# A change to a kernel

A Trainium2 kernel in raw Bass. Each change is traced through the code before it is run; then its result is given, and at the end why.

## The inputs

From the reference program:

~~~python
kernel_name = 'mk_gnn_resnorm_d1_gnn_r32_7b1ed2'
~~~

The reference program's inputs, by name, type and shape:

~~~text
x: float32 [50000, 160]
src: int32 [50000]
dst: int32 [50000]
edge_attr_16: float32 [50000, 16]
edge_attr_4: float32 [50000, 4]
node_vec1: float32 [50000, 1]
L0_gnn_Wfc1: float32 [16, 64]
L0_gnn_Wfc2: float32 [64, 192]
L0_gnn_Wsc0: float32 [64, 64]
L0_gnn_Wsc1: float32 [32, 32]
L0_gnn_Wl1_0: float32 [64, 64]
L0_gnn_Wl1_1: float32 [32, 32]
L0_gnn_Wl2_s: float32 [96, 64]
L0_gnn_Wl2_v: float32 [96, 32]
L0_gnn_Wa: float32 [96, 1]
~~~

## The kernel

This version passes the check below. Parts that the changes do not touch are left out, as marked.

~~~python
from contextlib import ExitStack
import concourse.bass as bass
from concourse import mybir
P = 128
F32 = mybir.dt.float32
I32 = mybir.dt.int32
ALU = mybir.AluOpType
ACT = mybir.ActivationFunctionType
AX_X = mybir.AxisListType.X
MUL0, MUL1 = 64, 32
VEC = 3 * MUL1
D = MUL0 + VEC
FC_IN, FC_H = 16, 64
HID = MUL0 + MUL1
BLOCK = 8
PAIRS = BLOCK // 2
GROUP = 4
RING = 4
REST = 6
EPS = 1e-5
XW = 1 + D
QX = XW
GW = XW + MUL1
GATE, CNT, LABEL = 0, 1 + D, 2 + D
SW = 2 + D
AW = 3 + D
WP = 96
WINDOW = 2 * WP
Y_C = 1 + D
YW = Y_C + 1 + MUL0
W_H = 0
W_W = W_H + PAIRS * P
W_E0 = W_W + 4 * P
W_E1 = W_E0 + P
W_Y0 = W_E1 + P
W_YB = W_Y0 + 2 * (1 + MUL0)
W_Y1 = W_YB + 2 * MUL1
W_S0 = W_Y1 + VEC + 1 + MUL0
W_S1 = W_S0 + 2 * MUL0
WC = W_S1 + VEC
def gnn_kernel(nc, table, src_t, dst_t, dst_rows, sh_t, ea_t, weights, out):
    NP = table.shape[0]
    T = src_t.shape[1]
    NB = T // BLOCK
    NQ = T // 2
    NG = NP // (P * GROUP)
    NT = NP // P
    EP = T * P
    BASE = EP + WINDOW
    ROWS = NP + P
    FILL = max(f for f in range(1, 9) if ROWS // P % f == 0)
    CH = 4
    assert NB > 2 and NG // RING > 2 and NG % 2 == 0 and T <= 512 and NT < CH * P
    inv8, inv32 = MUL0 ** -0.5, MUL1 ** -0.5
    inv96 = HID ** -0.5
    inv_fc = FC_H ** -0.5
    rows = nc.dram_tensor("rows", [BASE + ROWS, AW], F32, kind="Internal").ap()
    starts_dram = nc.dram_tensor("starts_dram", [CH * P], F32, kind="Internal").ap()
    with ExitStack() as ctx:
        def sb(name, shape, dt=F32):
            return ctx.enter_context(nc.sbuf_tensor(name, shape, dt))
        def sem(name):
            return ctx.enter_context(nc.semaphore(name))
        ps = ctx.enter_context(nc.psum_tensor("ps", [P, 8, 512], F32))
        wt = sb("wt", [P, WC])
        wy = sb("wy", [P, W_S1 + VEC - W_Y0])
        ident = sb("ident", [P, P])
        later_mask = sb("later_mask", [P, P])
        column = sb("column", [P, P])
        ones = sb("ones", [P, P])
        tile_base = sb("tile_base", [P, NT])
        srcs = sb("srcs", [P, T], I32)
        dsts_i = sb("dsts_i", [P, T], I32)
        dsts = sb("dsts", [P, T])
        shs = sb("shs", [P, T, 4])
        eas = sb("eas", [P, NB, P])
        zeros = sb("zeros", [P, FILL, AW])
        pads = sb("pads", [WP, 2, AW])
        heads_i = sb("heads_i", [1, T], I32)
        heads = sb("heads", [1, T])
        bound = sb("bound", [P, CH])
        seq = sb("seq", [P, 2, T], I32)
        greater = sb("greater", [P, T])
        wrong = sb("wrong", [P, 1])
        below = sb("below", [P, CH, T])
        tiles_below = sb("tiles_below", [P, CH])
        at_tile = sb("at_tile", [P, CH])
        at_tile_i = sb("at_tile_i", [P, CH], I32)
        picked = sb("picked", [P, CH, P], I32)
        picked_below = sb("picked_below", [P, CH, P])
        in_tile = sb("in_tile", [P, CH])
        starts = sb("starts", [P, CH])
        start_row = sb("start_row", [1, CH * P])
        node_base = sb("node_base", [1, NT])
        widths = sb("widths", [1, NT])
        widest = sb("widest", [1, 1])
        general = sb("general", [1, 1])
        general_i = sb("general_i", [1, 1], I32)
        moved_start = sb("moved_start", [1, NT])
        start_i = sb("start_i", [1, NT], I32)
        g_msg = sb("g_msg", [P, AW])
        g_dst = sb("g_dst", [P, P], I32)
        g_same = sb("g_same", [P, P])
        g_junk = sb("g_junk", [P, P])
        g_later = sb("g_later", [P, 1])
        g_spare = sb("g_spare", [P, 1])
        g_moved = sb("g_moved", [P, 1])
        g_row = sb("g_row", [P, 1], I32)
        g_sum = sb("g_sum", [P, AW])
        g_label = sb("g_label", [P, ROWS // P])
        src_now = sb("src_now", [P, BLOCK], I32)
        gat = sb("gat", [P, BLOCK, GW])
        sha = sb("sha", [P, PAIRS, 2, 4])
        x0 = sb("x0", [P, 2, 2, MUL0])
        qprod = sb("qprod", [P, 2, MUL1, 3])
        t_sb = sb("t_sb", [P, 2, 3, P])
        h_sb = sb("h_sb", [P, 2, P])
        e_sb = sb("e_sb", [P, 2, 3, P])
        mid = sb("mid", [P, 2, 4, P])
        z = sb("z", [P, 2, 2, 1 + D])
        msg = sb("msg", [P, BLOCK, AW])
        xin = sb("xin", [P, RING, GROUP, XW])
        win = sb("win", [WP, RING, GROUP, 2, AW])
        xa0 = sb("xa0", [P, 2, GROUP, MUL0])
        xa1 = sb("xa1", [P, 2, GROUP, VEC])
        lab = sb("lab", [WP, 2, GROUP, 2])
        hot = sb("hot", [WP, 2, GROUP, 2, P])
        agg = sb("agg", [P, 2, GROUP, D])
        xt0 = sb("xt0", [P, 2, GROUP // 2, P])
        xt1 = sb("xt1", [VEC, 2, GROUP, P])
        pre = sb("pre", [P, 2, GROUP, D])
        res = sb("res", [P, RING, GROUP, D])
        fin = sb("fin", [P, RING, GROUP, D])
        cnt = sb("cnt", [P, 2, GROUP])
        rcnt = sb("rcnt", [P, 2, GROUP])
        ra = sb("ra", [P, 2, GROUP])
        rr = sb("rr", [P, 2, GROUP])
        coef = sb("coef", [P, 2, GROUP])
        stats = sb("stats", [P, RING, GROUP, 6])
# ... lines 140 to 151 left out
        wrong_ps = ps[0:1, 7, 0:1]
        g_ps = ps[:, 7, 0:SW]
        xt0_ps = ps[:, 0, 0:GROUP // 2 * P].rearrange("p (k e) -> p k e", e=P)
        xt1_ps = ps[0:VEC, 1, :].rearrange("p (k e) -> p k e", k=GROUP)
        agg_ps = [ps[:, n:n + 2, :].rearrange("p c (k e) -> p (c k) e", k=2) for n in (2, 6)]
        sc0_ps = ps[:, 4:6, 0:2 * MUL0]
        sc1_ps = ps[:, 4:6, 2 * MUL0:2 * D]
# ... lines 159 to 164 left out
        consts_ready = sem("consts_ready")
        iotas_set = sem("iotas_set")
        iotas_ready = sem("iotas_ready")
        table_ready = sem("table_ready")
# ... lines 169 to 230 left out
        win_in = [sem(f"win_in{b}") for b in range(RING)]
        xa_ready = sem("xa_ready")
        lab_ready = sem("lab_ready")
        hot_ready = sem("hot_ready")
# ... lines 235 to 255 left out
        def edge_steps(engine, step, between={}):
# ... lines 257 to 268 left out
        def alive(i, j, behind):
            return not isinstance(i, int) or 0 <= PAIRS * i + j - behind < NQ
        def has(i, j, behind):
            return not isinstance(i, int) or PAIRS * i + j - behind >= 0
        def done(i, j, behind=0):
            return PAIRS * i + (j - behind + 1)
        def node_steps(engine, step):
            for g in range(2 * RING):
                step(g // RING, g % RING)
            with engine.Fori(2, NG // RING) as i:
                for b in range(RING):
                    step(i, b)
            for g in range(NG // RING * RING, NG + 8):
                step(g // RING, g % RING)
        def group_alive(i, b, behind):
            return not isinstance(i, int) or 0 <= RING * i + b - behind < NG
        def group_has(i, b, behind):
            return not isinstance(i, int) or RING * i + b - behind >= 0
        def groups(i, b, behind=0):
            return RING * i + (b - behind + 1)
        def tile_rows(ap, i, b, n=1):
            first = (RING * i + b) * (P * GROUP)
            return ap[bass.ds(first, n * P * GROUP), :].rearrange("(k p) w -> p k w", p=P)
        @block.sync
        def _(sp):
            first = slice(0, 2 * BLOCK * 4), slice(0, 2 * P)
            rest = slice(2 * BLOCK * 4, T * 4)
            sh_all = shs[:].rearrange("p t m -> p (t m)")
            ea_all = eas[:].rearrange("p b e -> p (b e)")
            sp.dma_start(srcs[:], src_t).then_inc(srcs_in, 16)
            sp.dma_start(wt[:], weights).then_inc(weights_in, 16)
            sp.dma_start(ea_all[:, first[1]], ea_t[:, first[1]]).then_inc(weights_in, 16)
            sp.dma_start(sh_all[:, first[0]], sh_t[:, first[0]]).then_inc(tables_in, 16)
            sp.dma_start(dsts_i[:], dst_t).then_inc(tables_in, 16)
            with nc.allow_non_contiguous_dma("one number of each tile of edges, once"):
                sp.dma_start(heads_i[:].unsqueeze(2),
                             dst_rows[0:EP].rearrange("(o t p) -> o t p", o=1, p=P)[:, :, 0:1]
                             ).then_inc(order_in, 16)
            for n in range(2):
                sp.dma_start(seq[:, n, :], dst_rows[n:n + EP].rearrange("(p k) -> p k", p=P)
                             ).then_inc(order_in, 16)
            sp.wait_ge(gathered[BLOCK - 1], 16)
            sp.dma_start(sh_all[:, rest], sh_t[:, rest]).then_inc(rest_in, 16)
            for n in range(REST):
                part = slice((2 + (NB - 2) * n // REST) * P, (2 + (NB - 2) * (n + 1) // REST) * P)
                sp.dma_start(ea_all[:, part], ea_t[:, part]).then_inc(rest_in, 16)
            sp.wait_ge(pads_ready, 1)
            sp.dma_start(rows[EP:BASE, :].rearrange("(p c) w -> p (c w)", c=2),
                         pads[:].rearrange("p c w -> p (c w)")).then_inc(pads_out, 16)
            def store_messages(i):
                for half in range(2):
                    sp.wait_ge(msg_ready, PAIRS * i + (2 * half + 2))
                    sp.dma_start(
                        rows[bass.ds(i * (BLOCK * P) + half * (4 * P), 4 * P), :].rearrange(
                            "(p n) w -> p (n w)", n=4),
                        msg[:, 4 * half:4 * half + 4, :].rearrange("p n w -> p (n w)")
                    ).then_inc(messages_out[half], 16)
            store_messages(0)
            sp.wait_ge(starts_ready, 1)
            with nc.allow_non_contiguous_dma("one number of each tile of nodes, once"):
                sp.dma_start(starts_dram.rearrange("(c p o) -> p c o", p=P, o=1),
                             starts[:].unsqueeze(2)).then_inc(starts_out, 16)
            sp.wait_ge(starts_out, 16)
            sp.dma_start(start_row[:], starts_dram.rearrange("(o n) -> o n", o=1)
# ... lines 333 to 342 left out
            with sp.If(is_general != 0):
                sp.wait_ge(zeros_set, 2)
                own = rows[BASE:BASE + ROWS, :].rearrange("(p r) w -> p r w", p=P)
                sp.dma_start(own.rearrange("p (r c) w -> p r (c w)", c=FILL),
                             zeros[:].rearrange("p c w -> p (c w)").unsqueeze(1).broadcast_to(
                                 [P, ROWS // P // FILL, FILL * AW])).then_inc(g_zeroed, 16)
                sp.wait_ge(g_zeroed, 16)
                with nc.allow_non_contiguous_dma("labels, in the general path"):
                    sp.dma_start(own[:, :, LABEL:AW], g_label[:].unsqueeze(2)
                                 ).then_inc(g_labelled, 16)
                sp.wait_ge(g_labelled, 16)
                def load_tile(t):
                    sp.dma_start(g_msg[:], rows[bass.ds(t * P, P), :]).then_inc(g_loaded, 16)
                    sp.dma_start(g_dst[:], dst_rows[bass.ds(t * P, P)].partition_broadcast(P)
                                 ).then_inc(g_loaded, 16)
                load_tile(0)
                with sp.Fori(1, T) as t:
                    sp.wait_ge(g_added, 16 * t)
                    load_tile(t)
                sp.wait_ge(g_added, 16 * T)
            def step(i, b):
                if group_alive(i, b, 0):
                    _, firsts = nc.values_load_multi_w_load_instructions(
                        start_i[0:1, bass.ds((RING * i + b) * GROUP, GROUP)],
                        engines=[mybir.EngineType.SP], min_val=0, max_val=BASE + NP - P,
                        skip_runtime_bounds_check_because="a start is a count of edges, or the first "
                        "of a tile's own rows")
                    if group_has(i, b, RING):
                        sp.wait_ge(agg_done, groups(i, b, RING))
                    for k, first in enumerate(firsts):
                        sp.dma_start(win[:, b, k].rearrange("p c w -> p (c w)"),
                                     rows[bass.ds(first, WINDOW), :].rearrange(
                                         "(p c) w -> p (c w)", c=2)).then_inc(win_in[b], 16)
                    if group_has(i, b, RING):
                        sp.wait_ge(pre_ready, groups(i, b, RING))
                        sp.wait_ge(ra_ready, groups(i, b, RING))
                        sp.dma_start(xin[:, b], tile_rows(table, i, b)).then_inc(x_in[b], 16)
                if b % 2 == 1 and group_alive(i, b, 8):
                    sp.wait_ge(fin_ready, groups(i, b, 8))
                    sp.dma_start(tile_rows(out, i, b - 9, 2),
                                 fin[:, b - 1:b + 1].rearrange("p g k w -> p (g k) w")
                                 ).then_inc(stored[b // 2], 16)
            node_steps(sp, step)
            for h in range(2):
                sp.wait_ge(stored[h], 16 * ((NG // 2 + 1 - h) // 2))
        @block.gpsimd
        def _(pool):
            nc.gpsimd.memset(ident[:], 0.0).then_inc(consts_set, 1)
            nc.gpsimd.memset(msg[:, :, CNT], 1.0).then_inc(consts_ready, 1)
            nc.gpsimd.memset(ones[:], 1.0).then_inc(consts_ready, 1)
            nc.gpsimd.memset(eps[:], EPS).then_inc(consts_ready, 1)
            pool.wait_ge(consts_set, 1)
            nc.gpsimd.affine_select(out=ident[:], in_=ident[:], compare_op=ALU.not_equal, fill=1.0,
                                    base=0, pattern=[[-1, P]], channel_multiplier=1
                                    ).then_inc(consts_ready, 1)
            pool.wait_ge(srcs_in, 16)
            def more_constants():
                for ap, pattern, base, mult in (
                        (column, [[1, P]], 0, 0), (tile_base, [[P, NT]], 0, 0),
                        (bound, [[P * P, CH]], 0, P), (node_base, [[P, NT]], BASE, 0),
                        (g_label, [[1, ROWS // P]], 0, ROWS // P), (g_spare, [[0, 1]], NP, 1)):
                    nc.gpsimd.iota(ap[:].bitcast(I32), pattern=pattern, base=base,
                                   channel_multiplier=mult).then_inc(iotas_set, 1)
                nc.gpsimd.memset(pads[:], 0.0).then_inc(pads_set, 1)
                nc.gpsimd.memset(later_mask[:], 1.0).then_inc(pads_set, 1)
                pool.wait_ge(pads_set, 2)
                nc.gpsimd.memset(pads[:, :, LABEL], -1.0).then_inc(pads_ready, 1)
                nc.gpsimd.affine_select(out=later_mask[:], in_=later_mask[:],
                                        compare_op=ALU.is_gt, fill=0.0, base=0,
                                        pattern=[[1, P]], channel_multiplier=-1
                                        ).then_inc(mask_ready, 1)
            def step(i, j):
                if not alive(i, j, 0):
                    return
                if j % 2 == 0:
                    for n in range(4):
                        if has(i, j, PAIRS):
                            pool.wait_ge(gathered[2 * j + n], 16 * i)
                    nc.gpsimd.tensor_copy(src_now[:, 2 * j:2 * j + 4],
                                          srcs[:, bass.ds(i * BLOCK + 2 * j, 4)]
                                          ).then_inc(src_ready, 1)
                    pool.wait_ge(src_ready, 2 * i + (j // 2 + 1))
                if has(i, j, PAIRS):
                    pool.wait_ge(t_ready, done(i, j, PAIRS))
                pool.sem_inc(gather_go, 1)
                for n in (2 * j, 2 * j + 1):
                    pool.indirect_dma_start(
                        out=gat[:, n, 0:XW], out_offset=None, in_=table,
                        in_offset=bass.IndirectOffsetOnAxis(ap=src_now[:, n:n + 1], axis=0)
                    ).then_inc(gathered[n], 16)
            def find_windows():
                pool.wait_ge(at_tile_i_ready, 1)
                for c in range(CH):
                    pool.indirect_dma_start(
                        out=picked[:, c, :], out_offset=None,
                        in_=dst_rows.rearrange("(t p) -> t p", p=P),
                        in_offset=bass.IndirectOffsetOnAxis(ap=at_tile_i[:, c:c + 1], axis=0)
                    ).then_inc(picked_in, 16)
            edge_steps(pool, step, {(0, 1): more_constants, (1, 3): find_windows})
            pool.wait_ge(prepared, 1)
            with pool.If(pool.value_load(general_i[0:1, 0:1], min_val=0, max_val=1) != 0):
                with pool.Fori(0, T) as t:
                    pool.wait_ge(g_sum_ready, t + 1)
                    pool.wait_ge(g_row_ready, t + 1)
                    pool.sem_inc(g_scatter_go, 1)
                    pool.indirect_dma_start(
                        out=rows, out_offset=bass.IndirectOffsetOnAxis(ap=g_row[:, 0:1], axis=0),
                        in_=g_sum[:], in_offset=None, compute_op=ALU.add).then_inc(g_added, 16)
            def step(i, b):
                b0, b3 = b % 2, (b - 3) % 2
                if group_alive(i, b, 0):
                    pool.wait_ge(x_in[b], 16 * (i + 1))
                    if group_has(i, b, 2):
                        pool.wait_ge(xt_ready, groups(i, b, 2))
                    for xa, n, w in ((xa0, 1, MUL0), (xa1, 1 + MUL0, VEC)):
                        last = nc.gpsimd.tensor_tensor(
                            xa[:, b0], xin[:, b, :, n:n + w],
                            xin[:, b, :, 0:1].broadcast_to([P, GROUP, w]), ALU.mult)
                    last.then_inc(xa_ready, 1)
                    pool.wait_ge(win_in[b], 16 * GROUP * (i + 1))
                    if group_has(i, b, 2):
                        pool.wait_ge(hot_ready, groups(i, b, 2))
                    nc.gpsimd.tensor_tensor(
                        lab[:, b0], win[:, b, :, :, LABEL],
                        tile_base[0:WP, bass.ds((RING * i + b) * GROUP, GROUP)].unsqueeze(2)
                        .broadcast_to([WP, GROUP, 2]), ALU.subtract).then_inc(lab_ready, 1)
                if group_alive(i, b, 3):
                    slot = (b - 3) % RING
                    pool.wait_ge(agg_ready, groups(i, b, 3))
                    pool.wait_ge(pre_ready, groups(i, b, 3))
                    if group_has(i, b, 3 + RING):
                        pool.wait_ge(fin_ready, groups(i, b, 3 + RING))
                    nc.gpsimd.tensor_tensor(res[:, slot], agg[:, b3], pre[:, b3], ALU.add
                                            ).then_inc(res_ready, 1)
            node_steps(pool, step)
        @block.tensor
        def _(pe):
            pe.wait_ge(weights_in, 32)
            pe.wait_ge(consts_ready, 4)
            pe.wait_ge(wy_ready, 5)
            def step(i, j):
                b0, b1, b2 = j % 2, (j - 1) % 2, (j - 2) % 2
                if alive(i, j, 0):
                    if has(i, j, 1):
                        pe.wait_ge(t_out, done(i, j, 1))
                    pe.wait_ge(q_ready, done(i, j))
                    nc.tensor.transpose(t_ps[:, 0, :],
                                        x0[:, b0].rearrange("p s w -> p (s w)"), ident[:])
                    for s in range(2):
                        last = nc.tensor.transpose(t_ps[:, 1 + s, :],
                                                   gat[:, 2 * j + s, 1 + MUL0:GW], ident[:])
                    last.then_inc(t_ready, 1)
                    if has(i, j, 1):
                        pe.wait_ge(h_out, done(i, j, 1))
                    nc.tensor.matmul(h_ps, wt[:, W_H + j * P:W_H + (j + 1) * P],
                                     eas[:, i, :] if isinstance(i, int)
                                     else eas[:, bass.ds(i, 1), :].squeeze(1),
                                     start=True, stop=True).then_inc(h_ready, 1)
                if alive(i, j, 1):
                    pe.wait_ge(t_out, done(i, j, 1))
                    if has(i, j, 2):
                        pe.wait_ge(e_out, done(i, j, 2))
                    nc.tensor.matmul(e_ps[:, 0, :], wt[:, W_E0:W_E0 + P], t_sb[:, b1, 0, :],
                                     start=True, stop=True)
                    nc.tensor.matmul(e_ps[:, 1:3, :].rearrange("p s e -> p (s e)"),
# ... lines 508 to 513 left out
                    for c in range(4):
                        w = W_W + c * P
                        last = nc.tensor.matmul(w_ps[:, c, :], wt[:, w:w + P], h_sb[:, b1, :],
                                                start=True, stop=True)
                    last.then_inc(w_ready, 1)
                if alive(i, j, 2):
                    pe.wait_ge(mid_ready, done(i, j, 2))
# ... lines 521 to 526 left out
                    for s in range(2):
                        last = nc.tensor.matmul(y_ps[:, s, 1 + MUL0:YW], mid[:, b2, 2 + s, :],
                                                wy[:, W_Y1 - W_Y0:W_S0 - W_Y0],
                                                start=True, stop=True)
                    last.then_inc(y_ready, 1)
            def spread_heads():
                pe.wait_ge(heads_ready, 1)
                nc.tensor.matmul(heads_ps, ones[0:1, :], heads[:], start=True,
                                 stop=True).then_inc(heads_spread, 1)
                pe.wait_ge(wrong_ready, 1)
                nc.tensor.matmul(wrong_ps, wrong[:], ones[:, 0:1], start=True,
                                 stop=True).then_inc(wrong_summed, 1)
            def wait_rest():
                pe.wait_ge(rest_in, 16 + 16 * REST)
            edge_steps(pe, step, {(0, 2): spread_heads, (1, 3): wait_rest})
            pe.wait_ge(prepared, 1)
            with pe.If(pe.value_load(general_i[0:1, 0:1], min_val=0, max_val=1) != 0):
                with pe.Fori(0, T) as t:
                    pe.wait_ge(g_same_ready, t + 1)
                    nc.tensor.matmul(g_ps, g_same[:], g_msg[:, 0:SW], start=True,
                                     stop=True).then_inc(g_summed, 1)
            def step(i, b):
                if group_alive(i, b, 0):
# ... lines 550 to 552 left out
                    for k in range(GROUP // 2):
                        nc.tensor.transpose(xt0_ps[:, k, :],
                                            xa0[:, b % 2, 2 * k:2 * k + 2, :].rearrange(
                                                "p k w -> p (k w)"), ident[:])
                    for k in range(GROUP):
                        last = nc.tensor.transpose(xt1_ps[:, k, :], xa1[:, b % 2, k, :],
                                                   ident[:])
                    last.then_inc(xt_ready, 1)
                if group_alive(i, b, 1):
                    b1 = (b - 1) % 2
                    pe.wait_ge(hot_ready, groups(i, b, 1))
                    if group_has(i, b, 3):
                        pe.wait_ge(agg_ready, groups(i, b, 3))
                    for k in range(GROUP):
                        for c in range(2):
                            last = nc.tensor.matmul(agg_ps[b1][:, k, 0:SW], hot[:, b1, k, c, :],
                                                    win[:, (b - 1) % RING, k, c, 0:SW],
                                                    start=c == 0, stop=c == 1)
                    last.then_inc(agg_done, 1)
                    pe.wait_ge(xt_out, groups(i, b, 1))
                    if group_has(i, b, 2):
                        pe.wait_ge(pre_ready, groups(i, b, 2))
                    for k in range(GROUP // 2):
                        nc.tensor.matmul(sc0_ps[:, k, :], xt0[:, b1, k, :],
                                         wy[:, W_S0 - W_Y0:W_S1 - W_Y0], start=True, stop=True)
                    for k in range(GROUP):
                        last = nc.tensor.matmul(
                            sc1_ps[:, k // 2, k % 2 * VEC:k % 2 * VEC + VEC], xt1[:, b1, k, :],
                            wy[0:VEC, W_S1 - W_Y0:WC - W_Y0], start=True, stop=True)
                    last.then_inc(sc_ready, 1)
            pe.wait_ge(msg_ready, NQ)
            node_steps(pe, step)
        @block.scalar
        def _(act):
            act.wait_ge(consts_ready, 4)
            nc.scalar.activation(std[:, 0, 0:1], eps[:], ACT.Silu).then_inc(table_ready, 1)
            def step(i, j):
                b0, b1, b2 = j % 2, (j - 1) % 2, (j - 2) % 2
                if alive(i, j, 0):
                    act.wait_ge(t_ready, done(i, j))
# ... lines 593 to 602 left out
                if alive(i, j, 1):
                    act.wait_ge(e_ready, done(i, j, 1))
                    if has(i, j, 3):
                        act.wait_ge(mid_ready, done(i, j, 3))
                    nc.scalar.activation(e_sb[:, b1].rearrange("p c e -> p (c e)"),
                                         e_ps.rearrange("p c e -> p (c e)"),
                                         ACT.Copy).then_inc(e_out, 1)
# ... lines 610 to 616 left out
            def step(i, b):
# ... lines 618 to 636 left out
                if group_alive(i, b, 2):
# ... lines 638 to 640 left out
                    for k in range(GROUP):
                        last = nc.scalar.activation(agg[:, b0, k, :], agg_ps[b0][:, k, 1:1 + D],
                                                    ACT.Copy, scale=coef[:, b0, k:k + 1])
                    last.then_inc(agg_ready, 1)
                if group_alive(i, b, 5):
                    act.wait_ge(shift_ready, groups(i, b, 5))
                    if past % 2 == 0 and group_has(i, b, 5 + RING):
                        act.wait_ge(stored[past // 2], 16 * (i + (b - 5 - past) // RING))
                    for k in range(GROUP):
                        last = nc.scalar.activation(fin[:, past, k, :], res[:, past, k, :],
                                                    ACT.Identity, bias=shift[:, past, k:k + 1],
                                                    scale=rstd[:, past, k:k + 1])
                    last.then_inc(fin_ready, 1)
            node_steps(act, step)
        @block.vector
        def _(dve):
# ... lines 657 to 672 left out
            def at(i, j):
                return bass.ds(i * BLOCK + 2 * j, 2)
            def step(i, j):
# ... lines 676 to 703 left out
                if alive(i, j, 2):
# ... lines 705 to 708 left out
                    nc.vector.tensor_tensor(mid[:, b0, 0:2, :], w_ps[:, 0:2, :],
                                            e_sb[:, b0, 0:1, :].broadcast_to([P, 2, P]),
                                            ALU.mult)
                    nc.vector.tensor_tensor(mid[:, b0, 2:4, :], w_ps[:, 2:4, :],
                                            e_sb[:, b0, 1:3, :], ALU.mult
                                            ).then_inc(mid_ready, 1)
                if alive(i, j, 3):
# ... lines 716 to 718 left out
                    nc.vector.tensor_tensor(
                        z[:, b1, :, 1 + MUL0:].rearrange("p s (v m) -> p s v m", m=3),
                        yb_ps.unsqueeze(3).broadcast_to([P, 2, MUL1, 3]),
                        sha[:, j3, :, 1:4].unsqueeze(2).broadcast_to([P, 2, MUL1, 3]),
                        ALU.mult).then_inc(zb_ready, 1)
                if alive(i, j, 3):
# ... lines 725 to 728 left out
                if alive(i, j, 3):
                    dve.wait_ge(zb_ready, done(i, j, 3))
                    dve.wait_ge(zc_ready, done(i, j, 3))
                    for s in range(2):
                        last = nc.vector.scalar_tensor_tensor(
                            out=msg[:, 2 * j3 + s, 0:1 + D], in0=y_ps[:, s, 0:Y_C],
                            scalar=sha[:, j3, s, 0:1], in1=z[:, b1, s, :],
                            op0=ALU.mult, op1=ALU.add)
                    last.then_inc(msg_ready, 1)
            def prepare_order():
                dve.wait_ge(order_in, 48)
                nc.vector.tensor_copy(heads[:], heads_i[:]).then_inc(heads_ready, 1)
                nc.vector.tensor_tensor(greater[:], seq[:, 0, :], seq[:, 1, :],
                                        ALU.is_gt).then_inc(greater_ready, 1)
                dve.wait_ge(iotas_set, 6)
                for ap in (column, tile_base, bound, node_base, g_label, g_spare):
                    nc.vector.tensor_copy(ap[:], ap[:].bitcast(I32)).then_inc(iotas_ready, 1)
                dve.wait_ge(greater_ready, 1)
                nc.vector.tensor_reduce(wrong[:], greater[:], AX_X, ALU.add
                                        ).then_inc(wrong_ready, 1)
            def prepare_tiles():
                dve.wait_ge(heads_spread, 1)
                dve.wait_ge(iotas_ready, 6)
                for c in range(CH):
                    last = nc.vector.tensor_scalar(below[:, c, :], heads_ps, bound[:, c:c + 1],
                                                   None, ALU.is_lt)
                last.then_inc(below_ready, 1)
                dve.wait_ge(below_ready, 1)
                nc.vector.tensor_reduce(tiles_below[:], below[:], AX_X, ALU.add
# ... lines 758 to 763 left out
            def clear():
                nc.vector.memset(zeros[:], 0.0).then_inc(zeros_set, 1)
                nc.vector.memset(g_sum[:], 0.0).then_inc(zeros_set, 1)
            def prepare_starts():
                dve.wait_ge(rest_in, 16 + 16 * REST)
                dve.wait_ge(picked_in, 16 * CH)
                nc.vector.tensor_tensor(picked_below[:], picked[:],
                                        bound[:].unsqueeze(2).broadcast_to([P, CH, P]),
                                        ALU.is_lt).then_inc(picked_below_ready, 1)
                dve.wait_ge(picked_below_ready, 1)
# ... lines 774 to 779 left out
            def prepare_flag():
                dve.wait_ge(starts_in, 16)
                nc.vector.tensor_tensor(widths[:], start_row[:, 1:NT + 1], start_row[:, 0:NT],
                                        ALU.subtract).then_inc(widths_ready, 1)
                dve.wait_ge(widths_ready, 1)
                nc.vector.tensor_reduce(widest[:], widths[:], AX_X, ALU.max
# ... lines 786 to 795 left out
                nc.vector.tensor_tensor(moved_start[:], node_base[:], start_row[:, 0:NT],
                                        ALU.subtract).then_inc(moved_start_ready, 1)
                dve.wait_ge(general_ready, 1)
                nc.vector.tensor_copy(general_i[:], general[:])
# ... lines 800 to 807 left out
            with dve.If(dve.value_load(general_i[0:1, 0:1], min_val=0, max_val=1) != 0):
                dve.wait_ge(mask_ready, 1)
                dve.wait_ge(zeros_set, 2)
                with dve.Fori(0, T) as t:
                    dve.wait_ge(g_loaded, 32 * t + 32)
                    nc.vector.tensor_scalar(g_same[:], g_dst[:], g_msg[:, LABEL:AW], None,
                                            ALU.is_equal).then_inc(g_same_ready, 1)
                    nc.vector.tensor_tensor(g_moved[:], g_spare[:], g_msg[:, LABEL:AW],
                                            ALU.subtract).then_inc(g_spare_ready, 1)
                    dve.wait_ge(g_same_ready, t + 1)
                    nc.vector.tensor_tensor(g_junk[:], g_same[:], later_mask[:], ALU.mult
# ... lines 819 to 830 left out
                    dve.wait_ge(g_summed, t + 1)
                    nc.vector.tensor_copy(g_sum[:, 0:SW], g_ps).then_inc(g_sum_ready, 1)
            def step(i, b):
                b0, past = b % 2, (b - 5) % RING
                if group_alive(i, b, 2):
# ... lines 836 to 843 left out
                    for sc, n, w in ((sc0_ps, 0, MUL0), (sc1_ps, MUL0, VEC)):
                        last = nc.vector.tensor_tensor(
                            pre[:, b0, :, n:n + w].rearrange("p (c k) w -> p c k w", k=2),
                            sc.rearrange("p c (k w) -> p c k w", k=2),
                            xin[:, slot, :, 1 + n:1 + n + w].rearrange(
                                "p (c k) w -> p c k w", k=2), ALU.add)
                    last.then_inc(pre_ready, 1)
                    dve.wait_ge(cnt_ready, g)
                    nc.vector.reciprocal(rcnt[:, b0], cnt[:, b0]).then_inc(rcnt_ready, 1)
# ... lines 853 to 869 left out
                if group_alive(i, b, 2):
                    dve.wait_ge(rr_ready, g)
                    nc.vector.tensor_tensor(coef[:, b0], rr[:, b0], agg_ps[b0][:, :, GATE],
                                            ALU.mult).then_inc(coef_ready, 1)
                if group_alive(i, b, 4):
                    nc.vector.bn_stats(stats[:, b, 3, :], res[:, b, 3, :]
                                       ).then_inc(stats_ready, 1)
                if group_alive(i, b, 0):
                    dve.wait_ge(lab_ready, groups(i, b))
                    if group_has(i, b, 2):
                        dve.wait_ge(agg_done, groups(i, b, 2))
                    nc.vector.tensor_tensor(
                        hot[:, b0].rearrange("p k c e -> p (k c) e"),
                        column[0:WP, :].unsqueeze(1).broadcast_to([WP, 2 * GROUP, P]),
                        lab[:, b0].rearrange("p k c -> p (k c)").unsqueeze(2)
                        .broadcast_to([WP, 2 * GROUP, P]), ALU.is_equal).then_inc(hot_ready, 1)
                if group_alive(i, b, 5):
                    dve.wait_ge(std_ready, groups(i, b, 5))
                    if group_has(i, b, 5 + RING):
                        dve.wait_ge(fin_ready, groups(i, b, 5 + RING))
                    nc.vector.reciprocal(rstd[:, past], std[:, past]).then_inc(rstd_ready, 1)
                if group_alive(i, b, 4):
                    dve.wait_ge(stats_ready, groups(i, b, 4))
                    dve.sem_inc(aggr_go, 1)
                    for k in range(GROUP):
                        last = nc.vector.bn_aggr(mv[:, b, k, :], stats[:, b, k, :])
                    last.then_inc(mv_ready, 1)
                if group_alive(i, b, 5):
                    dve.wait_ge(rstd_ready, groups(i, b, 5))
# ... lines 899 to 903 left out
def pack_weights(np, Wfc1, Wfc2, Wsc0, Wsc1, Wl1_0, Wl1_1, Wl2_s, Wl2_v, Wa):
# ... lines 905 to 910 left out
    for s in range(2):
        half = slice(s * MUL0, (s + 1) * MUL0)
        rows = slice(s * FC_H, (s + 1) * FC_H)
        for c in range(2):
            col = W_W + c * P + s * MUL0
            w[rows, col:col + MUL0] = Wfc2[:, c * MUL0:(c + 1) * MUL0]
        col = W_W + (2 + s) * P
        for m in range(3):
            w[rows, col + m:col + VEC:3] = Wfc2[:, P:P + MUL1]
        w[rows, col + VEC:col + P] = Wfc2[:, P + MUL1:]
        w[half, W_E0 + s * MUL0:W_E0 + (s + 1) * MUL0] = Wl1_0
        w[half, W_S0 + s * MUL0:W_S0 + (s + 1) * MUL0] = Wsc0
# ... lines 923 to 933 left out
def kernel(x, src, dst, edge_attr_16, edge_attr_4, node_vec1, **weights):
# ... lines 935 to 940 left out
    N, E = x.shape[0], src.shape[0]
    NP = (N // (2 * GROUP * P) + 1) * 2 * GROUP * P
    T = -(-E // (BLOCK * P)) * BLOCK
    EP = T * P
    def rows(v, n, fill=0):
        return np.concatenate([v, np.full((n - v.shape[0],) + v.shape[1:], fill, v.dtype)])
    def tiles(v):
        v = v.reshape(T // 4, P, 4, -1).transpose(1, 0, 2, 3)
        return np.ascontiguousarray(v).reshape(P, -1)
# ... lines 950 to 962 left out
    args = [nc.dram_tensor(name, v.shape, mybir.dt.from_np(v.dtype), kind="ExternalInput").ap()
            for name, v in arrays.items()]
    out = nc.dram_tensor("out", (NP, D), F32, kind="ExternalOutput").ap()
# ... lines 966 to 969 left out
~~~

## The check

Each version is built for the chip and then run in the instruction-level simulator with its race detector on. The run must end, and the outputs must be finite and agree with the reference within bounds. A version can fail by a data race, a semaphore race, a deadlock, NaN or inf, wrong values, a read of memory that it has not written, or a refusal by the build. The simulator fills memory that was never written with NaN and refuses most reads of bytes that still belong to an earlier tile. The race detector takes semaphore waits and drains, with what follows from them, as order. Queue order serves between TensorE's matmuls and transposes, except in the row-tile case below; on another engine it does not order a compute instruction's write after an earlier compute instruction's read, whatever the distance. It also counts as data races, when nothing orders them, two engines on one PSUM bank and 32-partition quadrant, reads included; two matmuls from different row tiles of one tiling mode into one bank and quadrant; and two Pool instructions in which different Q7 cores both read or both write the same 16 partitions, the cores being counted from each operand's start partition. A wait on an engine's compute instruction covers its earlier compute instructions. Most reads of SBUF or PSUM bytes last written under another tensor's name are refused, padding included.

## Change 1, to the kernel above

~~~diff
--- before.py
+++ after.py
@@ -24,8 +24,9 @@
 GATE, CNT, LABEL = 0, 1 + D, 2 + D
 SW = 2 + D
 AW = 3 + D
-WP = 96
-WINDOW = 2 * WP
+WP = 64
+WC_ROWS = 3
+WINDOW = WC_ROWS * WP
 Y_C = 1 + D
 YW = Y_C + 1 + MUL0
 W_H = 0
@@ -68,14 +69,14 @@
         later_mask = sb("later_mask", [P, P])
         column = sb("column", [P, P])
         ones = sb("ones", [P, P])
-        tile_base = sb("tile_base", [P, NT])
+        tile_base = sb("tile_base", [P, NT // 2])
         srcs = sb("srcs", [P, T], I32)
         dsts_i = sb("dsts_i", [P, T], I32)
         dsts = sb("dsts", [P, T])
         shs = sb("shs", [P, T, 4])
         eas = sb("eas", [P, NB, P])
         zeros = sb("zeros", [P, FILL, AW])
-        pads = sb("pads", [WP, 2, AW])
+        pads = sb("pads", [WP, WC_ROWS, AW])
         heads_i = sb("heads_i", [1, T], I32)
         heads = sb("heads", [1, T])
         bound = sb("bound", [P, CH])
@@ -120,11 +121,11 @@
         z = sb("z", [P, 2, 2, 1 + D])
         msg = sb("msg", [P, BLOCK, AW])
         xin = sb("xin", [P, RING, GROUP, XW])
-        win = sb("win", [WP, RING, GROUP, 2, AW])
+        win = sb("win", [P, RING, 2, WC_ROWS, AW])
         xa0 = sb("xa0", [P, 2, GROUP, MUL0])
         xa1 = sb("xa1", [P, 2, GROUP, VEC])
-        lab = sb("lab", [WP, 2, GROUP, 2])
-        hot = sb("hot", [WP, 2, GROUP, 2, P])
+        lab = sb("lab", [P, 2, 2, WC_ROWS])
+        hot = sb("hot", [P, 2, 2, WC_ROWS, P])
         agg = sb("agg", [P, 2, GROUP, D])
         xt0 = sb("xt0", [P, 2, GROUP // 2, P])
         xt1 = sb("xt1", [VEC, 2, GROUP, P])
@@ -286,6 +287,8 @@
             return not isinstance(i, int) or RING * i + b - behind >= 0
         def groups(i, b, behind=0):
             return RING * i + (b - behind + 1)
+        def side(h):
+            return slice(h * WP, (h + 1) * WP)
         def tile_rows(ap, i, b, n=1):
             first = (RING * i + b) * (P * GROUP)
             return ap[bass.ds(first, n * P * GROUP), :].rearrange("(k p) w -> p k w", p=P)
@@ -313,7 +316,7 @@
                 part = slice((2 + (NB - 2) * n // REST) * P, (2 + (NB - 2) * (n + 1) // REST) * P)
                 sp.dma_start(ea_all[:, part], ea_t[:, part]).then_inc(rest_in, 16)
             sp.wait_ge(pads_ready, 1)
-            sp.dma_start(rows[EP:BASE, :].rearrange("(p c) w -> p (c w)", c=2),
+            sp.dma_start(rows[EP:BASE, :].rearrange("(p c) w -> p (c w)", c=WC_ROWS),
                          pads[:].rearrange("p c w -> p (c w)")).then_inc(pads_out, 16)
             def store_messages(i):
                 for half in range(2):
@@ -370,9 +373,10 @@
                     if group_has(i, b, RING):
                         sp.wait_ge(agg_done, groups(i, b, RING))
                     for k, first in enumerate(firsts):
-                        sp.dma_start(win[:, b, k].rearrange("p c w -> p (c w)"),
+                        sp.dma_start(win[side(k // 2), b, k % 2].rearrange("p c w -> p (c w)"),
                                      rows[bass.ds(first, WINDOW), :].rearrange(
-                                         "(p c) w -> p (c w)", c=2)).then_inc(win_in[b], 16)
+                                         "(p c) w -> p (c w)", c=WC_ROWS)
+                                     ).then_inc(win_in[b], 16)
                     if group_has(i, b, RING):
                         sp.wait_ge(pre_ready, groups(i, b, RING))
                         sp.wait_ge(ra_ready, groups(i, b, RING))
@@ -398,11 +402,19 @@
             pool.wait_ge(srcs_in, 16)
             def more_constants():
                 for ap, pattern, base, mult in (
-                        (column, [[1, P]], 0, 0), (tile_base, [[P, NT]], 0, 0),
-                        (bound, [[P * P, CH]], 0, P), (node_base, [[P, NT]], BASE, 0),
-                        (g_label, [[1, ROWS // P]], 0, ROWS // P), (g_spare, [[0, 1]], NP, 1)):
-                    nc.gpsimd.iota(ap[:].bitcast(I32), pattern=pattern, base=base,
+                        (column[:], [[1, P]], 0, 0),
+                        (tile_base[:], [[GROUP * P, NG], [P, 2]], 0, 0),
+                        (bound[:], [[P * P, CH]], 0, P),
+                        (node_base[:], [[P, NT]], BASE, 0),
+                        (g_label[:], [[1, ROWS // P]], 0, ROWS // P),
+                        (g_spare[:], [[0, 1]], NP, 1)):
+                    nc.gpsimd.iota(ap.bitcast(I32), pattern=pattern, base=base,
                                    channel_multiplier=mult).then_inc(iotas_set, 1)
+                pool.wait_ge(iotas_set, 6)
+                nc.gpsimd.iota(tile_base[side(1), :].bitcast(I32),
+                               pattern=[[GROUP * P, NG], [P, 2]], base=2 * P,
+                               channel_multiplier=0).then_inc(iotas_set, 1)
+                pool.wait_ge(iotas_set, 7)
                 nc.gpsimd.memset(pads[:], 0.0).then_inc(pads_set, 1)
                 nc.gpsimd.memset(later_mask[:], 1.0).then_inc(pads_set, 1)
                 pool.wait_ge(pads_set, 2)
@@ -464,8 +476,8 @@
                         pool.wait_ge(hot_ready, groups(i, b, 2))
                     nc.gpsimd.tensor_tensor(
                         lab[:, b0], win[:, b, :, :, LABEL],
-                        tile_base[0:WP, bass.ds((RING * i + b) * GROUP, GROUP)].unsqueeze(2)
-                        .broadcast_to([WP, GROUP, 2]), ALU.subtract).then_inc(lab_ready, 1)
+                        tile_base[:, bass.ds((RING * i + b) * 2, 2)].unsqueeze(2)
+                        .broadcast_to([P, 2, WC_ROWS]), ALU.subtract).then_inc(lab_ready, 1)
                 if group_alive(i, b, 3):
                     slot = (b - 3) % RING
                     pool.wait_ge(agg_ready, groups(i, b, 3))
@@ -563,11 +575,13 @@
                     pe.wait_ge(hot_ready, groups(i, b, 1))
                     if group_has(i, b, 3):
                         pe.wait_ge(agg_ready, groups(i, b, 3))
-                    for k in range(GROUP):
-                        for c in range(2):
-                            last = nc.tensor.matmul(agg_ps[b1][:, k, 0:SW], hot[:, b1, k, c, :],
-                                                    win[:, (b - 1) % RING, k, c, 0:SW],
-                                                    start=c == 0, stop=c == 1)
+                    for k in range(2):
+                        for c in range(WC_ROWS):
+                            for h in range(2):
+                                last = nc.tensor.matmul(
+                                    agg_ps[b1][:, 2 * h + k, 0:SW], hot[side(h), b1, k, c, :],
+                                    win[side(h), (b - 1) % RING, k, c, 0:SW],
+                                    start=c == 0, stop=c == WC_ROWS - 1)
                     last.then_inc(agg_done, 1)
                     pe.wait_ge(xt_out, groups(i, b, 1))
                     if group_has(i, b, 2):
@@ -740,7 +754,7 @@
                 nc.vector.tensor_copy(heads[:], heads_i[:]).then_inc(heads_ready, 1)
                 nc.vector.tensor_tensor(greater[:], seq[:, 0, :], seq[:, 1, :],
                                         ALU.is_gt).then_inc(greater_ready, 1)
-                dve.wait_ge(iotas_set, 6)
+                dve.wait_ge(iotas_set, 7)
                 for ap in (column, tile_base, bound, node_base, g_label, g_spare):
                     nc.vector.tensor_copy(ap[:], ap[:].bitcast(I32)).then_inc(iotas_ready, 1)
                 dve.wait_ge(greater_ready, 1)
@@ -880,9 +894,9 @@
                         dve.wait_ge(agg_done, groups(i, b, 2))
                     nc.vector.tensor_tensor(
                         hot[:, b0].rearrange("p k c e -> p (k c) e"),
-                        column[0:WP, :].unsqueeze(1).broadcast_to([WP, 2 * GROUP, P]),
+                        column[:].unsqueeze(1).broadcast_to([P, 2 * WC_ROWS, P]),
                         lab[:, b0].rearrange("p k c -> p (k c)").unsqueeze(2)
-                        .broadcast_to([WP, 2 * GROUP, P]), ALU.is_equal).then_inc(hot_ready, 1)
+                        .broadcast_to([P, 2 * WC_ROWS, P]), ALU.is_equal).then_inc(hot_ready, 1)
                 if group_alive(i, b, 5):
                     dve.wait_ge(std_ready, groups(i, b, 5))
                     if group_has(i, b, 5 + RING):
~~~

### Trace

1. The hunks in order.
- Constants: `WP` goes 96 to 64, `WC_ROWS = 3` is new, `WINDOW` is 3*64.
- `tile_base` becomes [P, NT//2] and `pads` becomes [64, 3, AW].
- `win`, `lab` and `hot` become 128-partition tensors with dims 2 (tile of a side) and 3 (row of a partition).
- `side(h)` is a new helper.
- The SP pad store uses `c=WC_ROWS`. The SP window load targets `win[side(k // 2), b, k % 2]` and increments `win_in[b]`.
- Pool: the iota table takes APs, `tile_base` gets a two-dim pattern, a seventh iota on partitions 64..127 follows, and there are waits on `iotas_set` 6 and 7.
- Pool `lab` subtraction runs on 128 partitions.
- PE aggregation matmuls loop k, c, h, with K=64 at partition 0 or 64, into `agg_ps`.
- DVE waits for `iotas_set` 7, and `hot` is built on 128 partitions.

2. Constants. The old window was 2*96 = 192 rows and the new one is 3*64 = 192, so `BASE = EP + WINDOW`, the start bounds and the width test against `WINDOW` keep their numbers. `WC_ROWS` does not shadow `WC`, which still sizes `wt` and the slice `W_S1 - W_Y0:WC - W_Y0`.

3. Space. `win` was 4*4*2*163*4 = 20864 bytes per partition and is now 4*2*3*163*4 = 15648. `hot` goes from 8192 to 6144, `lab` from 64 to 48, and `pads` from 1304 to 1956. The total shrinks, so no space refusal arises.

4. Pads. `rows[EP:BASE]` has 192 rows, viewed as 64 partitions by 3*163, and `pads[:]` has the same shape. The memset of zero, then `pads[:, :, LABEL]` = -1 after `pads_set` 2, covers all three rows of each partition.

5. Window loads. For k=0..3 the destinations are (side 0, slot 0), (side 0, slot 1), (side 1, slot 0), (side 1, slot 1). Each is [64, 489] and its source is 192 rows as (64, 3*163). Partition p of side h holds rows first+3p..first+3p+2. All 128 partitions of `win[:, b]` are written by the four DMAs. Does the count hold? Four increments of 16 make 64 per group, and Pool waits `16 * GROUP * (i + 1)` = 64, 128, ... on the same `win_in[b]`. That is the full count, which the Trainium skill's DMA page requires before data is read. The next increments of that semaphore come only after `agg_done` of group g-4, whose chain passes through `hot_ready` and `lab_ready`, and so through Pool's wait. No semaphore race there.

6. Tile numbers. Group g covers tiles 4g..4g+3, whose nodes begin at 512g + 128k. Side 0 of `tile_base` at index 2g+k' holds 512g + 128k'. Side 1 adds `base=2 * P` = 256, giving 512g + 256 + 128k'. Tile k sits at side k//2 and slot k%2: for k=3, 512g+256+128 = 512g+384, correct. Size: NG*2 = NT/2 matches the tensor. Last group g=NG-1: indices 2NG-2 and 2NG-1, in bounds.

7. Iota ordering. Is the second write of partitions 64..127 ordered after the first? `pool.wait_ge(iotas_set, 6)` stands before it, and it covers the six iotas and Pool's earlier compute instructions. The seventh instruction starts at partition 64, so counted from its start cores 0..3 serve those partitions, whereas full-width instructions use cores 4..7 there. The wait before it, and `pool.wait_ge(iotas_set, 7)` before the pads memset, fence it from both neighbours. The Trainium skill's GPSIMD page warns that consecutive Pool instructions are no barrier between cores; both sides carry waits here.

8. DVE conversion. `dve.wait_ge(iotas_set, 7)` precedes the in-place copies of the six tensors, so side 1 is final before conversion. The loop there still lists six tensors, so `iotas_ready` still reaches 6. Could the new Pool waits hang? They depend only on Pool's own iotas, which wait for nothing later. No cycle.

9. Is the two-dim iota pattern legal on an AP with one free dim? Its count, NG*2, equals the elements. In the removed code pattern and AP both had one dim. No printed line or rule rejects it; some build risk stays, as the Trainium skill does not say.

10. `lab`. The input `win[:, b, :, :, LABEL]` is [128,2,3], `tile_base[:, ds(2g, 2)]` broadcasts to [128,2,3], and the output `lab[:, b0]` is [128,2,3]. All are SBUF, starting at partition 0. The overwrite of `lab` two groups later waits for `hot_ready` of g-2, which is its reader.

11. `hot`. `column[:]` broadcasts to [128,6,128], `lab` merged is [128,6] broadcast to the same, and the output is 6 by 128. `column` was filled on all 128 partitions. Both inputs start in quadrant 0. Its WAR against PE is `agg_done` of g-2. The incrementing matmul is k=1, c=2, h=1: does it cover the h=0 matmuls on the other row tile? A wait on an engine's compute instruction covers its earlier compute instructions, and the tensor page has matmuls completing in program order even when tiles run concurrently. Covered.

12. Row tiles and banks. `agg_ps` with n=2: rearrangement (c k) gives index 2h+k = bank 2+h, half k. So h=0 (rows 0..63) writes bank 2 only and h=1 (rows 64..127) writes bank 3 only; with n=6 these are banks 6 and 7. Issue order for k=0: (c0,h0) bank 2, (c0,h1) bank 3, (c1,h0) bank 2, and so on. Two different row tiles never meet in one bank. SW=162 fits the 256-word half.

13. Accumulation flags. In bank 2 the k=0 group runs c=0,1,2 with start at c=0, then k=1 starts at column 256 and clears the bank's bits. The k=0 group is complete by then and its data stays. The three matmuls of one (h,k) share one row tile, so queue order serves. K=64 with operands `hot[side(h)]` and `win[side(h)]` both start at 0 or both at 64, which are legal tile starts; M=128 takes all columns.

14. Other users of these banks. The edge phase's PSUM reads end before `pe.wait_ge(msg_ready, NQ)`. `g_ps` in bank 7 is read by DVE before `g_added`, which SP awaits before window loads, and the chain reaches PE via `hot_ready`. Two groups later the same bank is rewritten after `agg_ready` of g-2 (at step g+1, behind 3). `coef` reads `agg_ps` before ACT's `agg`. The `cnt` read is in left-out lines of `step`; its bank and column are unchanged. The following sc matmuls write banks 4 and 5 with K=128 and K=96, and transposes write 0 and 1, disjoint.

15. Correctness of sums. Each of 192 rows appears once as (p, c); its one-hot row against `column` selects the node; tile 2h+k lands at index 2h+k, as the readers of `agg_ps[b0][:, k]` expect. Only the fp32 order of summation changes.

16. Weighing. No fault was found. The riskiest access is the pair of row tiles running concurrently in the aggregation. It is closed by `agg_ps[b1][:, 2 * h + k, 0:SW]`, which gives each row tile its own bank. Next is the partition-64 iota, closed by waits 6 and 7. Residual risk is a builder check on the iota pattern. The forecast is a pass.

Verdict before the run: it passes the check (chance of passing: 85 in 100).

### Result

The version passed the check. It also gave the right result on a Trainium2 chip.

## Why change 1 passed

A near version failed with a data race:

~~~text
RaceCondition: Serialization hazard (Pool instruction with Q7 core 4 writing SBUF partitions 64-79 then Pool instruction with Q7 core 0 writing SBUF partitions 64-79): the earlier instruction is Pool instruction #16 and engine Pool is only synchronized with Pool instructions through #11 when the current instruction issues; two Q7 cores both reading, or both writing, the same 16 SBUF partitions at the same time can corrupt data and hang the Pool engine (seen on trn2 hardware). Make the Pool engine wait for the earlier instruction's completion before it issues the current one.
Earlier instruction:
[cut]
~~~

From that version to this one:

~~~diff
--- before.py
+++ after.py
@@ -404,6 +404,5 @@
                 for ap, pattern, base, mult in (
                         (column[:], [[1, P]], 0, 0),
-                        (tile_base[side(0), :], [[GROUP * P, NG], [P, 2]], 0, 0),
-                        (tile_base[side(1), :], [[GROUP * P, NG], [P, 2]], 2 * P, 0),
+                        (tile_base[:], [[GROUP * P, NG], [P, 2]], 0, 0),
                         (bound[:], [[P * P, CH]], 0, P),
                         (node_base[:], [[P, NT]], BASE, 0),
@@ -412,4 +411,9 @@
                     nc.gpsimd.iota(ap.bitcast(I32), pattern=pattern, base=base,
                                    channel_multiplier=mult).then_inc(iotas_set, 1)
+                pool.wait_ge(iotas_set, 6)
+                nc.gpsimd.iota(tile_base[side(1), :].bitcast(I32),
+                               pattern=[[GROUP * P, NG], [P, 2]], base=2 * P,
+                               channel_multiplier=0).then_inc(iotas_set, 1)
+                pool.wait_ge(iotas_set, 7)
                 nc.gpsimd.memset(pads[:], 0.0).then_inc(pads_set, 1)
                 nc.gpsimd.memset(later_mask[:], 1.0).then_inc(pads_set, 1)
~~~

The fragile place is `tile_base`, whose partitions 64 to 127 need a different base. The deciding rule comes from the message: two Pool instructions in which different Q7 cores write the same 16 partitions need a wait for the earlier one's completion. The cores are counted from the operand's start partition.

A full-width iota has core 4 write partitions 64-79. An iota on `tile_base[side(1), :]` starts at 64, so core 0 writes them. The near version placed that iota inside the loop with no wait. Its message names core 4 writing, then core 0 writing, with Pool synchronized only through #11 while the earlier instruction is #16. The earlier one is likely the `column` iota; the printed message does not name the pair.

This version writes all of `tile_base[:]` first, then has `pool.wait_ge(iotas_set, 6)` before the partition-64 iota. That wait also orders the overwrite of `tile_base`. `pool.wait_ge(iotas_set, 7)` fences the following memsets, of which `later_mask` is full-width, so core 4 again writes 64-79.

The second new risk, two row tiles in one PSUM bank and quadrant, is kept away by `agg_ps[b1][:, 2 * h + k, 0:SW]`: h=0 writes bank 2 or 6, h=1 writes bank 3 or 7.

The trace in hindsight. The forecast was right. Step 7 decided it: it counted cores from partition 64, set cores 0..3 against cores 4..7, and closed both sides with the waits for 6 and 7. Step 12 closed the row-tile risk by computing the banks. Step 9 left the two-dim iota pattern as a build doubt; the pass settles that the builder accepts it, and the chip run gave right values. In step 14 the `cnt` read rested on left-out lines of `step`.

To carry over. When a Pool instruction is added on an operand that starts at a partition other than 0, count its Q7 cores from that start and check for a completion wait on both sides against Pool instructions on the same partitions with another start.
